# Attention block: the sum over weighted neighbour rows moves from VectorE to TensorE accumulation in PSUM, with the ELU stages re-lagged around it

A Trainium2 kernel in raw Bass, reviewed for correctness before it was run.

## The reference

~~~python
import numpy as np
import jax
import jax.numpy as jnp
def _softmax(x, axis=-1):
    return jax.nn.softmax(x, axis=axis)
def _gelu(x):
    return jax.nn.gelu(x, approximate=True)
def _silu(x):
    return jax.nn.silu(x)
def _sigmoid(x):
    return jax.nn.sigmoid(x)
def _layernorm(x, axis=-1, eps=1e-05):
    m = jnp.mean(x, axis=axis, keepdims=True)
    v = jnp.var(x, axis=axis, keepdims=True)
    return (x - m) / jnp.sqrt(v + eps)
def _scatter_add(tgt, idx, src, axis=0):
    return tgt.at[idx].add(src)
def _segment_sum(src, seg, n):
    return jax.ops.segment_sum(src, seg, n)
kernel_name = 'mk_adj_preln_d2_adj_r2_489404'
def setup_inputs(seed: int=0):
    np.random.seed(seed)
    _w = jnp.asarray
    def _rec_inputs():
        import jax
        import jax.numpy as jnp
        _gk = jax.random.key(seed)
        x = -0.0002928 + 1 * jax.random.normal(jax.random.fold_in(_gk, 1), (8192, 256), jnp.float32)
        _a = jax.random.bernoulli(jax.random.fold_in(_gk, 2), 0.000244141, (8192, 8192))
        adj = _a.astype(jnp.int32)
        return (x, adj)
    x, adj = _rec_inputs()
    def _L0_gnn_setup():
        import jax, jax.numpy as jnp
        import numpy as np
        N = 4096
        D_IN = 256
        D_OUT = 256
        key = jax.random.key(seed)
        k1, k2, k3, k4 = jax.random.split(key, 4)
        node_feats = jax.random.normal(k1, (N, D_IN), dtype=jnp.float32)
        adj_matrix = jax.random.randint(k2, (N, N), 0, 2, dtype=jnp.int32)
        w_self = jax.random.normal(k3, (D_OUT, D_IN), dtype=jnp.float32) * D_IN ** (-0.5)
        w_neigh = jax.random.normal(k4, (D_OUT, D_IN), dtype=jnp.float32) * D_IN ** (-0.5)
        return {'node_feats': node_feats, 'adj_matrix': adj_matrix, 'w_self': w_self, 'w_neigh': w_neigh}
    _L0_gnn_all = _L0_gnn_setup()
    _L0_gnn_in = {k: v for k, v in _L0_gnn_all.items() if k in ('w_self', 'w_neigh')}
    del _L0_gnn_all
    def _L1_gnn_setup():
        import jax, jax.numpy as jnp
        import numpy as np
        NEG_SLOPE = 0.2
        N, IN_DIM, OUT_DIM, N_HEADS = (2048, 256, 256, 4)
        D_K = OUT_DIM // N_HEADS
        key = jax.random.key(seed)
        k1, k2, k3, k4, k5 = jax.random.split(key, 5)
        H = jax.random.normal(k1, (N, IN_DIM), dtype=jnp.float32)
        A = jax.random.randint(k2, (N, N), 0, 2, dtype=jnp.int32)
        W = jax.random.normal(k3, (IN_DIM, OUT_DIM), dtype=jnp.float32) * (1.0 / np.sqrt(IN_DIM))
        a_l = jax.random.normal(k4, (N_HEADS, D_K), dtype=jnp.float32) * 0.1
        a_r = jax.random.normal(k5, (N_HEADS, D_K), dtype=jnp.float32) * 0.1
        return {'H': H, 'A': A, 'W': W, 'a_l': a_l, 'a_r': a_r}
    _L1_gnn_all = _L1_gnn_setup()
    _L1_gnn_in = {k: v for k, v in _L1_gnn_all.items() if k in ('W', 'a_l', 'a_r')}
    del _L1_gnn_all
    return {'x': x, 'adj': adj, 'L0_gnn_w_self': _L0_gnn_in['w_self'], 'L0_gnn_w_neigh': _L0_gnn_in['w_neigh'], 'L1_gnn_W': _L1_gnn_in['W'], 'L1_gnn_a_l': _L1_gnn_in['a_l'], 'L1_gnn_a_r': _L1_gnn_in['a_r']}
def reference(x, adj, L0_gnn_w_self, L0_gnn_w_neigh, L1_gnn_W, L1_gnn_a_l, L1_gnn_a_r):
    import jax
    import jax.numpy as jnp
    def _L0_gnn_ref(node_feats, adj_matrix, w_self, w_neigh):
        import jax, jax.numpy as jnp
        import numpy as np
        N = 4096
        D_IN = 256
        D_OUT = 256
        adj_f = adj_matrix.astype(node_feats.dtype)
        s = adj_f @ node_feats[:, 0]
        has_neigh = jnp.sum(adj_matrix, axis=1) > 0
        s = jnp.where(has_neigh, s, jnp.zeros_like(s))
        neigh_term = s[:, None] * jnp.sum(w_neigh, axis=1)[None, :]
        return jax.nn.relu(node_feats @ w_self.T + neigh_term)
    def _L1_gnn_ref(H, A, W, a_l, a_r):
        import jax, jax.numpy as jnp
        import numpy as np
        NEG_SLOPE = 0.2
        N, IN_DIM, OUT_DIM, N_HEADS = (2048, 256, 256, 4)
        D_K = OUT_DIM // N_HEADS
        n = H.shape[0]
        mask = A + jnp.eye(n, dtype=A.dtype) > 0
        Wh = (H @ W).reshape(n, N_HEADS, D_K)
        sl = jnp.einsum('nhd,hd->nh', Wh, a_l)
        sr = jnp.einsum('nhd,hd->nh', Wh, a_r)
        e = jax.nn.leaky_relu(sl[:, :, None] + sr.T[None, :, :], negative_slope=NEG_SLOPE)
        e = jnp.where(mask[:, None, :], e, -jnp.inf)
        alpha = jnp.nan_to_num(jax.nn.softmax(e, axis=2), nan=0.0)
        out = jnp.einsum('nhm,mhd->nhd', alpha, Wh).reshape(n, OUT_DIM)
        return jax.nn.elu(out)
    h = jnp.maximum(_layernorm(x, axis=-1), 0.0)
    x = x + _L0_gnn_ref(h, adj, L0_gnn_w_self, L0_gnn_w_neigh)
    h = jnp.maximum(_layernorm(x, axis=-1), 0.0)
    x = x + _L1_gnn_ref(h, adj, L1_gnn_W, L1_gnn_a_l, L1_gnn_a_r)
    return x
_drawn_inputs = setup_inputs
def setup_inputs(seed=0):
    import zlib
    import numpy as np
    out = dict(_drawn_inputs(seed))
    spreads = {}
    factors = {'L1_gnn_a_l': 32.675}
    for name, (base, spread) in spreads.items():
        noise = np.random.default_rng([zlib.crc32(name.encode()), seed]).standard_normal(out[name].shape)
        drawn = base * np.exp(spread * noise) if base else spread * noise
        out[name] = jnp.asarray(drawn.astype(out[name].dtype))
    for name, factor in factors.items():
        out[name] = (out[name] * factor).astype(out[name].dtype)
    return out
~~~

## The kernel before

This version passed the check below.

Parts that the change does not touch are left out, as marked.

~~~python
from contextlib import ExitStack
import concourse.bass as bass
from concourse import mybir
F32 = mybir.dt.float32
I32 = mybir.dt.int32
U32 = mybir.dt.uint32
ALU = mybir.AluOpType
ACT = mybir.ActivationFunctionType
AX = mybir.AxisListType
P = 128
EPS = 1e-5
SLOPE = 0.2
RING = 3
PEELED = 3
SENT = 8
SLOTS = 16
NEAR = 8
ALWAYS = 6
CAND = SLOTS + 1
ABSENT = 65536.0
FAR = 1e30
def preln_gnn_gat_kernel(nc, x, adj, w_self, w_neigh, w_gat, a_l, a_r, out):
    N, D = x.shape
    HEADS, DK = a_l.shape
    TILES = N // P
    HALF = N // 2
    DC = D // P
    ROW = D + 2 * HEADS
    SR, SL = D, D + HEADS
    XCH = 8
    ROUNDS = TILES // RING
    assert TILES == RING * ROUNDS + 1 and D == 2 * P and HEADS * DK == D
    SORT, UPD, SCORE, MIX = 4, 2, 4, 4
    KEY0 = HALF - 0.5
    OVF, SORTED = 7, 23
    KEYS = SORTED + SLOTS
    h0_dram = nc.dram_tensor("h0_table", [N, 1], F32, kind="Internal").ap()
    row_dram = nc.dram_tensor("row_table", [N, ROW], F32, kind="Internal").ap()
    x_tiles = x.rearrange("(t p) d -> p t d", p=P)
    with ExitStack() as ctx:
        def sb(name, shape, dt=F32):
            return ctx.enter_context(nc.sbuf_tensor(name, shape, dt))
        def ps(name):
            return ctx.enter_context(nc.psum_tensor(name, [P, 512], F32))
        def sem(name):
            return ctx.enter_context(nc.semaphore(name))
        def ring(name, shape, dt=F32):
            return [sb(f"{name}{i}", shape, dt) for i in range(RING)]
        big = sb("big", [P, 2 * RING * (HALF + SENT)], I32)
        A = [big[:, s * (HALF + SENT):(s + 1) * (HALF + SENT)] for s in range(2 * RING)]
        bigf = big[:].bitcast(F32)
        G = [bigf[:, i * CAND * ROW:(i + 1) * CAND * ROW].rearrange("p (j c) -> p j c", c=ROW) for i in range(RING)]
        at = (2 * RING - 1) * (HALF + SENT)
        w_raw, wn_raw, wneighT = (bigf[:, at + i * DC * D:at + (i + 1) * DC * D].rearrange("p (c d) -> p c d", c=DC)
                                  for i in range(3))
        al_b, ar_b, wa_tmp = (bigf[:, at + (3 * DC + i) * D:at + (3 * DC + i + 1) * D] for i in range(3))
        X = sb("x_rows", [P, TILES, D])
        keys_all = sb("keys_all", [P, TILES, SLOTS])
        stat0 = sb("stat0", [P, TILES, 6])
        mean0 = sb("mean0", [P, TILES])
        rstd0 = sb("rstd0", [P, TILES])
        nmr0 = sb("nmr0", [P, TILES])
        tmp0 = sb("tmp0", [P, TILES])
        h0c = sb("h0_columns", [P, TILES])
        h0r = sb("h0_rows", [TILES, P])
        ident = sb("ident", [P, P])
        ones = sb("ones", [P, P])
        eps = sb("eps", [P, 1])
# ... lines 69 to 141 left out
        def behind(k, r, lag):
            return k + (r - lag) // RING, (r - lag) % RING
        def later_round(k):
            return not isinstance(k, int) or k > 0
        def wait_alone(eng, sem, value):
# ... lines 147 to 149 left out
            eng.wait_ge(sem, value)
        def run(eng, *stages):
            def step(k, r):
                for stage, lag in stages:
# ... lines 154 to 161 left out
            for t in range(RING * ROUNDS, TILES + max(lag for _, lag in stages)):
                step(t // RING, t % RING)
        def x_tile(k, r):
            return X[:, bass.ds(num(k, r), 1), :].rearrange("p a d -> p (a d)")
        with nc.Block() as block:
# ... lines 167 to 184 left out
            def _(pool):
                nc.gpsimd.memset(ident[:], 0.0).then_inc(pool_consts, 1)
                nc.gpsimd.iota(rown[:], [[-P, TILES]], base=0, channel_multiplier=-1,
                               allow_small_or_imprecise_dtypes=True).then_inc(pool_consts, 1)
                nc.gpsimd.iota(mcol[:], [[1, P]], base=0, channel_multiplier=0,
                               allow_small_or_imprecise_dtypes=True).then_inc(pool_consts, 1)
                pool.wait_ge(pool_consts, 3)
                nc.gpsimd.affine_select(out=ident[:], in_=ident[:], compare_op=ALU.not_equal, fill=1.0,
# ... lines 193 to 197 left out
                def ask(r, j, signal):
                    nc.gpsimd.indirect_dma_start(
                        out=h0g[r][:, j:j + 1], out_offset=None, in_=h0_dram[:, :],
                        in_offset=bass.IndirectOffsetOnAxis(ap=nbr[r][:, j:j + 1], axis=0),
                        bounds_check=N - 1, oob_is_err=False).then_inc(signal, 16)
                def gather(k, r):
                    t = num(k, r)
                    wait_alone(pool, sort_step, (t + 1) * SORT)
                    if later_round(k):
                        wait_alone(pool, counted, t - RING + 1)
# ... lines 208 to 230 left out
            def _(dve):
# ... lines 232 to 238 left out
                for c in range(TILES // XCH):
                    dve.wait_ge(x_in[c], 16)
                    for t in range(c * XCH, (c + 1) * XCH):
                        last = nc.vector.bn_stats(stat0[:, t, :], X[:, t, :])
                last.then_inc(stat0_done, 1)
                dve.wait_ge(stat0_done, 1)
                def ln(ins, n):
# ... lines 246 to 257 left out
                ln(nc.vector.tensor_tensor(h0c[:], h0c[:], nmr0[:], ALU.add), 6)
                nc.vector.tensor_scalar(h0c[:], h0c[:], 0.0, None, ALU.max).then_inc(h0_done, 1)
                dve.wait_ge(w_in, 16 * 5)
                dve.wait_ge(consts, 1)
# ... lines 262 to 280 left out
                def sort(k, r):
                    t = num(k, r)
                    def step(ins, n):
                        ins.then_inc(sort_step, 1)
                        if n < SORT:
                            wait_alone(dve, sort_step, t * SORT + n)
                    if later_round(k):
                        wait_alone(dve, keys_kept, t - RING + 1)
# ... lines 289 to 295 left out
                def update(k, r):
                    t = num(k, r)
                    def step(ins, n):
                        ins.then_inc(upd_step, 1)
                        wait_alone(dve, upd_step, t * UPD + n)
                    wait_alone(dve, u_ready, t + 1)
                    step(nc.vector.scalar_tensor_tensor(x_tile(k, r), p_u[r][:, 0:D], 0.0, x_tile(k, r), ALU.max, ALU.add), 1)
# ... lines 303 to 315 left out
            def _(act):
# ... lines 317 to 321 left out
                for i, dst in enumerate((wselfT[:], wneighT)):
                    act.wait_ge(w_turned, i + 1)
                    nc.scalar.copy(dst.rearrange("p c d -> p (c d)"), p_u[i][:]).then_inc(w_copied, 1)
                act.wait_ge(vs_done, 1)
                nc.scalar.copy(vsum[:], p_u[2][:, 0:D]).then_inc(vs_copied, 1)
                act.wait_ge(ln0_step, 3)
                nc.scalar.activation(tmp0[:], tmp0[:], ACT.Sqrt, bias=eps[:], scale=1.0 / D).then_inc(sd0_done, 1)
# ... lines 329 to 332 left out
                def make_keys(k, r):
                    t = num(k, r)
                    act.wait_ge(searched, 2 * t + 2)
                    if later_round(k):
                        act.wait_ge(sort_step, (t - RING + 1) * SORT)
                        act.wait_ge(valid_ready, t - RING + 1)
                    nc.scalar.activation(near_half[r][:], found[r][:, 0:8], ACT.Copy, bias=KEY0, scale=-1.0
# ... lines 340 to 342 left out
                def list_neighbours(k, r):
                    t = num(k, r)
                    act.wait_ge(sort_step, (t + 1) * SORT)
                    if later_round(k):
                        act.wait_ge(h0_near[r], k * 16 * NEAR)
                        act.wait_ge(h0_far, t - RING + 1)
                    sorted_keys = keys[r][:, SORTED:KEYS]
                    nc.scalar.activation(nbr[r][:], sorted_keys, ACT.Copy, bias=KEY0, scale=-1.0).then_inc(nbr_ready, 1)
                    nc.scalar.copy(keys_all[:, bass.ds(t, 1), :].rearrange("p a j -> p (a j)"), sorted_keys
                                   ).then_inc(keys_kept, 1)
                def keep_counts(k, r):
# ... lines 354 to 359 left out
                    act.wait_ge(count_copied, 2 * t + 2)
                    nc.scalar.copy(degree_int[0:1, bass.ds(t, 1)], degree[0:1, bass.ds(t, 1)]).then_inc(degree_ready, 1)
                def first_norm(k, r):
                    t = num(k, r)
                    if later_round(k):
                        wait_alone(act, h_turned, t - RING + 1)
                    nc.scalar.activation(h[r][:], x_tile(k, r), ACT.Relu, bias=nmr0[:, bass.ds(t, 1)],
                                         scale=rstd0[:, bass.ds(t, 1)]).then_inc(h_ready, 1)
                    act.wait_ge(h_turned, t + 1)
                    if later_round(k):
                        act.wait_ge(u_ready, t - RING + 1)
                    nc.scalar.copy(hT[r][:], p_hT[:, 0:D]).then_inc(hT_ready, 1)
                def sum_neighbours(k, r):
# ... lines 373 to 376 left out
                    act.wait_ge(s_summed, t + 1)
                    nc.scalar.activation(sdiag[r][:], ident[:], ACT.Copy, scale=svec[r][:]).then_inc(sdiag_ready, 1)
                def deviation(k, r):
                    act.wait_ge(mv_ready, num(k, r) + 1)
# ... lines 381 to 392 left out
                def write_rows(k, r):
# ... lines 394 to 398 left out
                    act.wait_ge(row_copied, t + 1)
                    act.dma_start(row_dram[bass.ds(t * P, P), :], rows[r][:]).then_inc(row_out[r], 16)
                run(act, (list_neighbours, 1), (keep_counts, 1), (first_norm, 2), (deviation, 3), (second_norm, 4),
                    (write_rows, 4), (sum_neighbours, 2), (make_keys, 0))
# ... lines 403 to 405 left out
            def _(pe):
                pe.wait_ge(w_in, 16 * 5)
                pe.wait_ge(pool_consts, 5)
                for i, raw in enumerate((w_raw, wn_raw)):
                    for c in range(DC):
                        for o in range(DC):
                            at_col = c * D + o * P
                            last = nc.tensor.transpose(p_u[i][:, at_col:at_col + P], raw[:, o, c * P:(c + 1) * P], ident[:])
                    last.then_inc(w_turned, 1)
                pe.wait_ge(w_copied, 2)
                pe.wait_ge(consts, 1)
                for c in range(DC):
                    last = nc.tensor.matmul(p_u[2][:, 0:D], ones[:], wneighT[:, c, :], start=(c == 0), stop=(c == DC - 1))
                last.then_inc(vs_done, 1)
                pe.wait_ge(h0_done, 1)
                nc.tensor.transpose(p_cnt[0:TILES, 0:P], h0c[:], ident[:]).then_inc(h0_turned, 1)
                pe.wait_ge(h0_copied, 1)
                pe.wait_ge(vs_copied, 1)
                pe.wait_ge(wa_step, 4 * DC)
                def count(k, r):
                    t = num(k, r)
                    pe.wait_ge(valid_ready, t + 1)
                    if not (isinstance(t, int) and t == 0):
                        pe.wait_ge(degree_ready, t)
                    nc.tensor.matmul(p_cnt[:, 0:KEYS], ones[:], valid[r][:], start=True, stop=True).then_inc(counted, 1)
                def turn_first(k, r):
                    t = num(k, r)
# ... lines 433 to 435 left out
                    for c in range(DC):
                        last = nc.tensor.transpose(p_hT[:, c * P:(c + 1) * P], h[r][:, c * P:(c + 1) * P], ident[:])
                    last.then_inc(h_turned, 1)
                def first_product(k, r):
                    t = num(k, r)
                    pe.wait_ge(hT_ready, t + 1)
                    if later_round(k):
                        pe.wait_ge(upd_step, (t - RING) * UPD + 1)
                    for c in range(DC):
                        nc.tensor.matmul(p_u[r][:, 0:D], hT[r][:, c * P:(c + 1) * P], wselfT[:, c, :],
                                         start=(c == 0), stop=False)
                    pe.wait_ge(sdiag_ready, t + 1)
                    nc.tensor.matmul(p_u[r][:, 0:D], sdiag[r][:], vsum[:], start=False, stop=True).then_inc(u_ready, 1)
                def table_rows(k, r):
                    t = num(k, r)
# ... lines 451 to 453 left out
                    for c in range(DC):
                        last = nc.tensor.transpose(p_gT[:, c * P:(c + 1) * P], g[r][:, c * P:(c + 1) * P], ident[:])
                    last.then_inc(g_turned, 1)
                    pe.wait_ge(gT_ready, t + 1)
                    if not (isinstance(t, int) and t == 0):
                        pe.wait_ge(row_copied, t)
                    for c in range(DC):
                        last = nc.tensor.matmul(p_row[:, 0:ROW], gT[r][:, c * P:(c + 1) * P], wx[:, c, :],
                                                start=(c == 0), stop=(c == DC - 1))
                    last.then_inc(row_ready, 1)
                run(pe, (count, 1), (turn_first, 2), (table_rows, 4), (first_product, 2))
        tiles_listed, list_step = sem("tiles_listed"), sem("list_step")
# ... lines 466 to 469 left out
        D_STEPS = 7
# ... lines 471 to 481 left out
        with nc.Block() as block:
            @block.sync
            def _(sp):
                def load(i, t):
                    sp.wait_ge(d_free, i + 1)
                    sp.dma_start(x_at(t), x[bass.ds(t * P, P), :]).then_inc(d_in, 16)
                    for s in range(2):
                        sp.dma_start(A[s][:, 0:HALF], adj[bass.ds(t * P, P), s * HALF:(s + 1) * HALF]).then_inc(d_in, 16)
                        sp.dma_start(h0_all[s], h0_dram[s * HALF:(s + 1) * HALF, :].rearrange("n o -> o n")
                                     .broadcast_to([P, HALF])).then_inc(d_in, 16)
                each_dense_tile(sp, load)
            @block.vector
            def _(dve):
# ... lines 495 to 507 left out
                nc.vector.tensor_copy(dense_count[:], dense_sum[:])
                nc.vector.tensor_scalar(dense_tile[:], order[:], -1.0, 0.0, ALU.add, ALU.max).then_inc(tiles_listed, 1)
                dve.sem_inc(d_free, 1)
                def sums(i, t):
# ... lines 512 to 530 left out
            def _(act):
                def norms(i, t):
                    wait_alone(act, d_in, (i + 1) * 16 * 5)
                    nc.scalar.activation(h[0][:], x_at(t), ACT.Relu, bias=nmr0[:, bass.ds(t, 1)],
                                         scale=rstd0[:, bass.ds(t, 1)]).then_inc(d_h, 1)
                    act.wait_ge(d_hT, i + 1)
                    nc.scalar.copy(hT[0][:], p_hT[:, 0:D]).then_inc(d_hT_copied, 1)
# ... lines 538 to 545 left out
                    act.wait_ge(d_row_copied, i + 1)
                    act.dma_start(row_dram[bass.ds(t * P, P), :], rows[0][:]).then_inc(d_out, 16)
                    act.wait_ge(d_out, (i + 1) * 16)
                    act.sem_inc(d_free, 1)
                each_dense_tile(act, norms)
            @block.tensor
            def _(pe):
                def products(i, t):
                    pe.wait_ge(d_h, i + 1)
                    for c in range(DC):
                        last = nc.tensor.transpose(p_hT[:, c * P:(c + 1) * P], h[0][:, c * P:(c + 1) * P], ident[:])
                    last.then_inc(d_hT, 1)
                    pe.wait_ge(d_hT_copied, i + 1)
                    for c in range(DC):
                        last = nc.tensor.matmul(p_u[0][:, 0:D], hT[0][:, c * P:(c + 1) * P], wselfT[:, c, :],
                                                start=(c == 0), stop=(c == DC - 1))
                    last.then_inc(d_u, 1)
                    pe.wait_ge(d_g, i + 1)
                    for c in range(DC):
                        last = nc.tensor.transpose(p_gT[:, c * P:(c + 1) * P], g[0][:, c * P:(c + 1) * P], ident[:])
                    last.then_inc(d_gT, 1)
                    pe.wait_ge(d_gT_copied, i + 1)
                    for c in range(DC):
                        last = nc.tensor.matmul(p_row[:, 0:ROW], gT[0][:, c * P:(c + 1) * P], wx[:, c, :],
                                                start=(c == 0), stop=(c == DC - 1))
                    last.then_inc(d_row, 1)
                each_dense_tile(pe, products)
        tables_ready, table_step = sem("tables_ready"), sem("table_step")
        lists_ready, self_in = sem("lists_ready"), [sem(f"self_in{i}") for i in range(RING)]
        rows_in = [sem(f"rows_in{i}") for i in range(RING)]
        score_step, shifted, exp_done = sem("score_step"), sem("shifted"), sem("exp_done")
        mix_step, mixed, mixed_exp, low_ready = sem("mix_step"), sem("mixed"), sem("mixed_exp"), sem("low_ready")
        res_step, res_ready = sem("res_step"), sem("res_ready")
        res_out = [sem(f"res_out{i}") for i in range(RING)]
        lists, mixv, low, res = nbr, h, y, g
        at = RING * CAND * ROW
        penalty = bigf[:, at:at + TILES * CAND].rearrange("p (t j) -> p t j", j=CAND)
        gone = bigf[:, at + TILES * CAND:at + TILES * (CAND + SLOTS)].rearrange("p (t j) -> p t j", j=SLOTS)
        with nc.Block() as block:
            @block.sync
            def _(sp):
                def own_rows(k, r):
                    t = num(k, r)
                    if later_round(k):
                        sp.wait_ge(mixed, t - RING + 1)
                    sp.dma_start(G[r][:, 0, :], row_dram[bass.ds(t * P, P), :]).then_inc(self_in[r], 16)
                def write(k, r):
                    t = num(k, r)
                    sp.wait_ge(res_ready, t + 1)
                    sp.dma_start(out[bass.ds(t * P, P), :], res[r][:]).then_inc(res_out[r], 16)
                run(sp, (own_rows, 0), (write, 3))
                for r in range(RING):
                    sp.wait_ge(res_out[r], 16 * len(range(r, TILES, RING)))
            @block.gpsimd
            def _(pool):
                pool.wait_ge(tables_ready, 1)
                def ask(r, j, signal):
                    nc.gpsimd.indirect_dma_start(
                        out=G[r][:, j + 1, :], out_offset=None, in_=row_dram[:, :],
                        in_offset=bass.IndirectOffsetOnAxis(ap=lists[r][:, j:j + 1], axis=0),
                        bounds_check=N - 1, oob_is_err=False).then_inc(signal, 16)
                def gather(k, r):
                    t = num(k, r)
                    wait_alone(pool, lists_ready, t + 1)
                    if later_round(k):
                        wait_alone(pool, mixed, t - RING + 1)
                    for j in range(ALWAYS):
                        ask(r, j, rows_in[r])
                    due = pool.value_load(due_int[0:1, bass.ds(t, 1)], min_val=16 * ALWAYS, max_val=16 * SLOTS)
                    with pool.If(due > 16 * ALWAYS):
                        ask(r, ALWAYS, rows_in[r])
                        with pool.If(due > 16 * (ALWAYS + 1)):
                            ask(r, ALWAYS + 1, rows_in[r])
                            with pool.If(due > 16 * (ALWAYS + 2)):
                                ask(r, ALWAYS + 2, rows_in[r])
                                with pool.If(due > 16 * (ALWAYS + 3)):
                                    for j in range(ALWAYS + 3, SLOTS):
                                        ask(r, j, rows_in[r])
                run(pool, (gather, 0))
            @block.scalar
            def _(act):
                def list_rows(k, r):
                    t = num(k, r)
                    if later_round(k):
                        act.wait_ge(mixed, t - RING + 1)
                    nc.scalar.activation(lists[r][:], keys_all[:, bass.ds(t, 1), :].rearrange("p a j -> p (a j)"),
                                         ACT.Copy, bias=KEY0, scale=-1.0).then_inc(lists_ready, 1)
                def exps(k, r):
                    act.wait_ge(shifted, num(k, r) + 1)
                    nc.scalar.activation(pr[r][:], sc[r][:], ACT.Exp).then_inc(exp_done, 1)
                def elu_low(k, r):
                    t = num(k, r)
                    act.wait_ge(mixed, t + 1)
                    if later_round(k):
                        act.wait_ge(res_ready, t - RING + 1)
                    nc.scalar.activation(low[r][:], mixv[r][:], ACT.Exp).then_inc(mixed_exp, 1)
                    act.wait_ge(mixed_exp, t + 1)
                    nc.scalar.activation(low[r][:], low[r][:], ACT.Relu, bias=1.0, scale=-1.0).then_inc(low_ready, 1)
                run(act, (list_rows, 0), (elu_low, 2), (exps, 1))
            @block.vector
            def _(dve):
                def table(ins, n):
                    ins.then_inc(table_step, 1)
                    dve.wait_ge(table_step, n)
                nc.vector.tensor_scalar(due[:], degree[:], float(ALWAYS), 16.0, ALU.max, ALU.mult)
                table(nc.vector.tensor_scalar(due_all[:], degree[:], float(ALWAYS + 3), 16.0 * SLOTS,
                                              ALU.is_gt, ALU.mult), 1)
                nc.vector.tensor_tensor(due_int[:], due[:], due_all[:], ALU.max).then_inc(tables_ready, 1)
                nc.vector.memset(penalty[:, :, 0], 0.0)
                nc.vector.tensor_scalar(gone, keys_all[:], KEY0 + 0.5 - N, -FAR, ALU.is_lt, ALU.mult)
                table(nc.vector.tensor_tensor(penalty[:, :, 1:CAND], keys_all[:],
                                              rown[:].rearrange("p (t o) -> p t o", o=1).broadcast_to([P, TILES, SLOTS]),
                                              ALU.is_equal), 2)
                table(nc.vector.scalar_tensor_tensor(penalty[:, :, 1:CAND], penalty[:, :, 1:CAND], -FAR, gone,
                                                     ALU.mult, ALU.add), 3)
                due_of = [dve.alloc_register(f"due{i}") for i in range(RING)]
                due_total = [dve.alloc_register(f"due_total{i}") for i in range(RING)]
                for r in range(RING):
                    dve.reg_mov(due_total[r], 0)
                def heads(ap, n):
                    return ap.rearrange("p (o h) -> p o h", o=1).broadcast_to([P, n, HEADS])
                def after_score(k, r, n):
                    dve.wait_ge(score_step, num(k, r) * SCORE + n)
                def read_due(k, r):
                    t = num(k, r)
                    dve.reg_mov(due_of[r], dve.value_load(due_int[0:1, bass.ds(t, 1)], min_val=16 * ALWAYS, max_val=16 * SLOTS))
                    dve.reg_add(due_total[r], due_total[r], due_of[r])
                def score(k, r):
                    wait_alone(dve, self_in[r], (k + 1) * 16)
                    dve.wait_ge(rows_in[r], dve.snap(due_total[r]))
                    nc.vector.tensor_tensor(sc[r][:], G[r][:, :, SR:SR + HEADS], heads(G[r][:, 0, SL:SL + HEADS], CAND),
                                            ALU.add).then_inc(score_step, 1)
                def mask(k, r):
                    after_score(k, r, 1)
                    out_of_it = penalty[:, bass.ds(num(k, r), 1), :].rearrange("p a (j o) -> p (a j) o", o=1
                                                                              ).broadcast_to([P, CAND, HEADS])
                    nc.vector.tensor_tensor(sc[r][:], sc[r][:], out_of_it, ALU.add).then_inc(score_step, 1)
                def leaky(k, r):
                    after_score(k, r, 2)
                    nc.vector.scalar_tensor_tensor(sc2[r][:], sc[r][:], SLOPE, sc[r][:], ALU.mult, ALU.max
                                                   ).then_inc(score_step, 1)
                def highest(k, r):
                    after_score(k, r, 3)
                    nc.vector.tensor_reduce(mx[r][:], sc2[r][:].rearrange("p j h -> p h j"), AX.X, ALU.max
                                            ).then_inc(score_step, 1)
                def shift(k, r):
                    after_score(k, r, 4)
                    nc.vector.tensor_tensor(sc[r][:], sc2[r][:], heads(mx[r][:], CAND), ALU.subtract).then_inc(shifted, 1)
                def after_mix(k, r, n):
                    dve.wait_ge(mix_step, num(k, r) * MIX + n)
                def sum_exps(k, r):
                    dve.wait_ge(exp_done, num(k, r) + 1)
                    nc.vector.tensor_reduce(den[r][:], pr[r][:].rearrange("p j h -> p h j"), AX.X, ALU.add
                                            ).then_inc(mix_step, 1)
                def invert(k, r):
                    after_mix(k, r, 1)
                    nc.vector.reciprocal(rden[r][:], den[r][:]).then_inc(mix_step, 1)
                def weights(k, r):
                    after_mix(k, r, 2)
                    nc.vector.tensor_tensor(pr[r][:], pr[r][:], heads(rden[r][:], CAND), ALU.mult).then_inc(mix_step, 1)
                def mix(k, r):
                    def weigh(n):
                        after_mix(k, r, 3)
                        w = pr[r][:, 0:n, :].rearrange("p j (h o) -> p j h o", o=1).broadcast_to([P, n, HEADS, DK])
                        wh = G[r][:, 0:n, 0:D]
                        nc.vector.tensor_tensor(wh.rearrange("p j (h k) -> p j h k", h=HEADS),
                                                wh.rearrange("p j (h k) -> p j h k", h=HEADS), w, ALU.mult
                                                ).then_inc(mix_step, 1)
                        after_mix(k, r, 4)
                        nc.vector.tensor_reduce(mixv[r][:], wh.rearrange("p j d -> p d j"), AX.X, ALU.add
                                                ).then_inc(mixed, 1)
                    filled = dve.snap(due_of[r])
                    with dve.If(filled > 16 * (ALWAYS + 1)):
                        with dve.If(filled > 16 * (ALWAYS + 2)):
                            weigh(CAND)
                        with dve.Else():
                            weigh(ALWAYS + 3)
                    with dve.Else():
                        with dve.If(filled > 16 * ALWAYS):
                            weigh(ALWAYS + 2)
                        with dve.Else():
                            weigh(ALWAYS + 1)
                def add_high(k, r):
                    if later_round(k):
                        dve.wait_ge(res_out[r], k * 16)
                    dve.wait_ge(mixed, num(k, r) + 1)
                    nc.vector.scalar_tensor_tensor(res[r][:], mixv[r][:], 0.0, x_tile(k, r), ALU.max, ALU.add
                                                   ).then_inc(res_step, 1)
                def add_low(k, r):
                    t = num(k, r)
                    dve.wait_ge(res_step, t + 1)
                    dve.wait_ge(low_ready, t + 1)
                    nc.vector.tensor_tensor(res[r][:], res[r][:], low[r][:], ALU.subtract).then_inc(res_ready, 1)
                run(dve, (read_due, 0), (score, 0), (add_high, 1), (mask, 0), (leaky, 0), (highest, 0), (shift, 0),
                    (add_low, 1), (sum_exps, 0), (invert, 0), (weights, 0), (mix, 0))
        e_free, e_in, e_block_in, e_block_free = sem("e_free"), sem("e_in"), sem("e_block_in"), sem("e_block_free")
        e_diag, e_spread, e_args, e_exps, e_turned, e_copied, e_product = (
            sem(f"e_{n}") for n in ("diag", "spread", "args", "exps", "turned", "copied", "product"))
        e_step, e_tile_step, e_low, e_low_exp, e_res, e_out = (
            sem(f"e_{n}") for n in ("step", "tile_step", "low", "low_exp", "res", "out"))
        BLOCKS = HALF // P
        E_STEPS, E_TILE_STEPS = 12, 7
        off = [2 * (HALF + SENT)]
        def take(width):
            off[0] += width
            return bigf[:, off[0] - width:off[0]]
        e_self, e_rows, e_mask, e_neg = take(ROW), take(ROW), take(P), take(P)
        e_dg, e_raw, e_sc, e_p, e_pT = (take(HEADS * P) for _ in range(5))
        e_rel, e_mx, e_bm, e_new, e_dc, e_corr, e_sum, e_l = (take(HEADS) for _ in range(8))
        e_acc, e_lowv = take(D), take(D)
        def per_head(ap):
            return ap.rearrange("p (h m) -> p h m", h=HEADS)
        def over_columns(ap, n):
            return ap.rearrange("p (h o) -> p h o", o=1).broadcast_to([P, HEADS, n])
        def every_head(ap):
            return ap.rearrange("p (o m) -> p o m", o=1).broadcast_to([P, HEADS, P])
        def each_block(eng, i, body):
            for s in range(2):
                with eng.Fori(0, BLOCKS) as b:
                    body((i * 2 + s) * BLOCKS + b, s, b)
        with nc.Block() as block:
            @block.sync
            def _(sp):
                def load(i, t):
                    sp.wait_ge(e_free, i + 1)
                    for s in range(2):
                        sp.dma_start(A[s][:, 0:HALF], adj[bass.ds(t * P, P), s * HALF:(s + 1) * HALF]).then_inc(e_in, 16)
                    sp.dma_start(e_self, row_dram[bass.ds(t * P, P), :]).then_inc(e_in, 16)
                    def block_rows(n, s, b):
                        sp.wait_ge(e_block_free, n + 1)
                        sp.dma_start(e_rows, row_dram[bass.ds(b * P + s * HALF, P), :]).then_inc(e_block_in, 16)
                    each_block(sp, i, block_rows)
                    sp.wait_ge(e_res, i + 1)
                    sp.dma_start(out[bass.ds(t * P, P), :], res[0][:]).then_inc(e_out, 16)
                    sp.wait_ge(e_out, (i + 1) * 16)
                    sp.sem_inc(e_free, 1)
                each_dense_tile(sp, load)
            @block.vector
            def _(dve):
                dve.sem_inc(e_free, 1)
                dve.sem_inc(e_block_free, 1)
                def attend(i, t):
# ... lines 788 to 796 left out
                    def one_block(n, s, b):
# ... lines 798 to 822 left out
                        wait_alone(dve, e_product, n + 1)
                        nc.vector.tensor_tensor(e_acc, e_acc, p_u[2][:, 0:D], ALU.add).then_inc(e_block_free, 1)
                        wait_alone(dve, e_block_free, n + 2)
                        dve.sem_inc(e_step, 1)
# ... lines 827 to 837 left out
            def _(act):
                def exps(i, t):
                    def one_block(n, s, b):
                        act.wait_ge(e_args, n + 1)
                        nc.scalar.activation(e_corr, e_dc, ACT.Exp)
                        nc.scalar.activation(e_p, e_sc, ACT.Exp).then_inc(e_exps, 1)
                        act.wait_ge(e_turned, n + 1)
                        nc.scalar.copy(e_pT, p_u[1][:]).then_inc(e_copied, 1)
                    each_block(act, i, one_block)
                    act.wait_ge(e_low, i + 1)
                    nc.scalar.activation(e_lowv, e_lowv, ACT.Exp).then_inc(e_low_exp, 1)
                each_dense_tile(act, exps)
            @block.tensor
            def _(pe):
                def products(i, t):
                    def one_block(n, s, b):
                        pe.wait_ge(e_diag, n + 1)
                        nc.tensor.matmul(p_u[0][:], ones[:], e_dg, start=True, stop=True).then_inc(e_spread, 1)
                        pe.wait_ge(e_exps, n + 1)
                        for q in range(HEADS):
                            last = nc.tensor.transpose(p_u[1][:, q * P:(q + 1) * P], e_p[:, q * P:(q + 1) * P], ident[:])
                        last.then_inc(e_turned, 1)
                        pe.wait_ge(e_copied, n + 1)
                        for q in range(HEADS):
                            last = nc.tensor.matmul(p_u[2][:, q * DK:(q + 1) * DK], e_pT[:, q * P:(q + 1) * P],
                                                    e_rows[:, q * DK:(q + 1) * DK], start=True, stop=True)
                        last.then_inc(e_product, 1)
                    each_block(pe, i, one_block)
                each_dense_tile(pe, products)
_INS = ["x", "adj", "L0_gnn_w_self", "L0_gnn_w_neigh", "L1_gnn_W", "L1_gnn_a_l", "L1_gnn_a_r"]
def kernel(**inputs):
# ... lines 869 to 874 left out
    for name in _INS:
        a = _np.ascontiguousarray(inputs[name])
        arrays[f"in_{name}_dram"] = a
        args.append(nc.dram_tensor(f"in_{name}_dram", a.shape, _mybir.dt.from_np(a.dtype), kind="ExternalInput").ap())
    args.append(nc.dram_tensor("out_0_dram", inputs["x"].shape, _mybir.dt.float32, kind="ExternalOutput").ap())
# ... lines 880 to 883 left out
~~~

## The change

In the sparse attention pass, VectorE both multiplied the gathered rows by their softmax weights and reduced them over the candidates. The new version keeps the multiply on VectorE and lets the idle TensorE add the weighted rows, using identity matmuls that accumulate into `p_u[r]`. Branches on the tile's gathered count skip rows that were not weighed. The residual add and the ELU read the sum straight from PSUM, and the lags of `elu_low` and `add_low` grow by one step to give TensorE time.

~~~diff
--- before.py
+++ after.py
@@ -29,9 +29,9 @@
     SR, SL = D, D + HEADS
     XCH = 8
     ROUNDS = TILES // RING
     assert TILES == RING * ROUNDS + 1 and D == 2 * P and HEADS * DK == D
-    SORT, UPD, SCORE, MIX = 4, 2, 4, 4
+    SORT, UPD, SCORE, MIX = 4, 2, 4, 3
     KEY0 = HALF - 0.5
     OVF, SORTED = 7, 23
     KEYS = SORTED + SLOTS
     h0_dram = nc.dram_tensor("h0_table", [N, 1], F32, kind="Internal").ap()
@@ -573,12 +573,12 @@
         tables_ready, table_step = sem("tables_ready"), sem("table_step")
         lists_ready, self_in = sem("lists_ready"), [sem(f"self_in{i}") for i in range(RING)]
         rows_in = [sem(f"rows_in{i}") for i in range(RING)]
         score_step, shifted, exp_done = sem("score_step"), sem("shifted"), sem("exp_done")
-        mix_step, mixed, mixed_exp, low_ready = sem("mix_step"), sem("mixed"), sem("mixed_exp"), sem("low_ready")
+        mix_step, weighed, mixed, mixed_exp, low_ready = sem("mix_step"), sem("weighed"), sem("mixed"), sem("mixed_exp"), sem("low_ready")
         res_step, res_ready = sem("res_step"), sem("res_ready")
         res_out = [sem(f"res_out{i}") for i in range(RING)]
-        lists, mixv, low, res = nbr, h, y, g
+        lists, low, res = nbr, y, g
         at = RING * CAND * ROW
         penalty = bigf[:, at:at + TILES * CAND].rearrange("p (t j) -> p t j", j=CAND)
         gone = bigf[:, at + TILES * CAND:at + TILES * (CAND + SLOTS)].rearrange("p (t j) -> p t j", j=SLOTS)
         with nc.Block() as block:
@@ -634,15 +634,15 @@
                     act.wait_ge(shifted, num(k, r) + 1)
                     nc.scalar.activation(pr[r][:], sc[r][:], ACT.Exp).then_inc(exp_done, 1)
                 def elu_low(k, r):
                     t = num(k, r)
-                    act.wait_ge(mixed, t + 1)
+                    act.wait_ge(res_step, t + 1)
                     if later_round(k):
                         act.wait_ge(res_ready, t - RING + 1)
-                    nc.scalar.activation(low[r][:], mixv[r][:], ACT.Exp).then_inc(mixed_exp, 1)
+                    nc.scalar.activation(low[r][:], p_u[r][:, 0:D], ACT.Exp).then_inc(mixed_exp, 1)
                     act.wait_ge(mixed_exp, t + 1)
                     nc.scalar.activation(low[r][:], low[r][:], ACT.Relu, bias=1.0, scale=-1.0).then_inc(low_ready, 1)
-                run(act, (list_rows, 0), (elu_low, 2), (exps, 1))
+                run(act, (list_rows, 0), (elu_low, 3), (exps, 1))
             @block.vector
             def _(dve):
                 def table(ins, n):
                     ins.then_inc(table_step, 1)
@@ -702,43 +702,61 @@
                     nc.vector.reciprocal(rden[r][:], den[r][:]).then_inc(mix_step, 1)
                 def weights(k, r):
                     after_mix(k, r, 2)
                     nc.vector.tensor_tensor(pr[r][:], pr[r][:], heads(rden[r][:], CAND), ALU.mult).then_inc(mix_step, 1)
-                def mix(k, r):
-                    def weigh(n):
+                def weigh(k, r):
+                    def weigh_rows(n):
                         after_mix(k, r, 3)
                         w = pr[r][:, 0:n, :].rearrange("p j (h o) -> p j h o", o=1).broadcast_to([P, n, HEADS, DK])
-                        wh = G[r][:, 0:n, 0:D]
-                        nc.vector.tensor_tensor(wh.rearrange("p j (h k) -> p j h k", h=HEADS),
-                                                wh.rearrange("p j (h k) -> p j h k", h=HEADS), w, ALU.mult
-                                                ).then_inc(mix_step, 1)
-                        after_mix(k, r, 4)
-                        nc.vector.tensor_reduce(mixv[r][:], wh.rearrange("p j d -> p d j"), AX.X, ALU.add
-                                                ).then_inc(mixed, 1)
+                        wh = G[r][:, 0:n, 0:D].rearrange("p j (h k) -> p j h k", h=HEADS)
+                        nc.vector.tensor_tensor(wh, wh, w, ALU.mult).then_inc(weighed, 1)
                     filled = dve.snap(due_of[r])
                     with dve.If(filled > 16 * (ALWAYS + 1)):
                         with dve.If(filled > 16 * (ALWAYS + 2)):
-                            weigh(CAND)
+                            weigh_rows(CAND)
                         with dve.Else():
-                            weigh(ALWAYS + 3)
+                            weigh_rows(ALWAYS + 3)
                     with dve.Else():
                         with dve.If(filled > 16 * ALWAYS):
-                            weigh(ALWAYS + 2)
+                            weigh_rows(ALWAYS + 2)
                         with dve.Else():
-                            weigh(ALWAYS + 1)
+                            weigh_rows(ALWAYS + 1)
                 def add_high(k, r):
                     if later_round(k):
                         dve.wait_ge(res_out[r], k * 16)
                     dve.wait_ge(mixed, num(k, r) + 1)
-                    nc.vector.scalar_tensor_tensor(res[r][:], mixv[r][:], 0.0, x_tile(k, r), ALU.max, ALU.add
+                    nc.vector.scalar_tensor_tensor(res[r][:], p_u[r][:, 0:D], 0.0, x_tile(k, r), ALU.max, ALU.add
                                                    ).then_inc(res_step, 1)
                 def add_low(k, r):
                     t = num(k, r)
                     dve.wait_ge(res_step, t + 1)
                     dve.wait_ge(low_ready, t + 1)
                     nc.vector.tensor_tensor(res[r][:], res[r][:], low[r][:], ALU.subtract).then_inc(res_ready, 1)
-                run(dve, (read_due, 0), (score, 0), (add_high, 1), (mask, 0), (leaky, 0), (highest, 0), (shift, 0),
-                    (add_low, 1), (sum_exps, 0), (invert, 0), (weights, 0), (mix, 0))
+                run(dve, (read_due, 0), (score, 0), (add_low, 2), (mask, 0), (leaky, 0), (highest, 0), (shift, 0),
+                    (add_high, 1), (sum_exps, 0), (invert, 0), (weights, 0), (weigh, 0))
+            @block.tensor
+            def _(pe):
+                def sum_rows(k, r):
+                    t = num(k, r)
+                    def add(j, start=False, stop=False):
+                        return nc.tensor.matmul(p_u[r][:, 0:D], ident[:], G[r][:, j, 0:D], start=start, stop=stop)
+                    filled = pe.value_load(due_int[0:1, bass.ds(t, 1)], min_val=16 * ALWAYS, max_val=16 * SLOTS)
+                    pe.wait_ge(weighed, t + 1)
+                    if later_round(k):
+                        pe.wait_ge(res_ready, t - RING + 1)
+                    add(0, start=True)
+                    with pe.If(filled > 16 * ALWAYS):
+                        add(ALWAYS + 1)
+                        with pe.If(filled > 16 * (ALWAYS + 1)):
+                            add(ALWAYS + 2)
+                            with pe.If(filled > 16 * (ALWAYS + 2)):
+                                for j in range(ALWAYS + 3, CAND):
+                                    add(j)
+                    for j in range(1, ALWAYS + 1):
+                        last = add(j, stop=(j == ALWAYS))
+                    last.then_inc(mixed, 1)
+                pe.wait_ge(tables_ready, 1)
+                run(pe, (sum_rows, 0))
         e_free, e_in, e_block_in, e_block_free = sem("e_free"), sem("e_in"), sem("e_block_in"), sem("e_block_free")
         e_diag, e_spread, e_args, e_exps, e_turned, e_copied, e_product = (
             sem(f"e_{n}") for n in ("diag", "spread", "args", "exps", "turned", "copied", "product"))
         e_step, e_tile_step, e_low, e_low_exp, e_res, e_out = (
~~~

## The check

The check is the build for the chip, then a run in the instruction-level simulator with its race detector on. The run must end, and the outputs must be finite and agree with the reference within bounds. The ways it can end:

A. it passes
B. a data race: two accesses to the same memory (SBUF, PSUM or DRAM) that nothing orders, a PSUM bank conflict among them
C. a semaphore race: a wait that different increments can meet, or an increment or clear that is not ordered with a wait and can change what the wait sees
D. deadlock or hang: instructions wait on each other for ever, whether the build finds the cycle, the simulator stops, or the run times out
E. NaN or inf turns up in an output or on the way
F. wrong values: finite, but they differ from the reference by more than the check allows
G. a read of memory that was never written or still holds another tile's data, or an access out of bounds
H. the build refuses the kernel: no space, an operand or instruction that the hardware rules do not allow, or a check of the builder such as low-precision accumulation
I. the chip stops the program with an error

## The review, before the run

**PSUM `p_u[r]`.** The writer is PE `sum_rows`. The readers are DVE `add_high` and ACT `elu_low`.
- RAW: `add_high` waits `dve.wait_ge(mixed, num(k, r) + 1)`, and the increment sits on the last matmul. PE matmuls complete in program order (Trainium skill, TensorE page), so one increment covers the group.
- DVE against ACT on one bank: simultaneous reads would also collide (Trainium skill, PSUM page). Here `act.wait_ge(res_step, t + 1)` puts the Exp after `add_high` has completed.
- WAR three tiles later: PE waits `res_ready >= t - RING + 1`. That increment is on `add_low`, which waited for both `res_step` and `low_ready`; ACT waited for `mixed_exp` before the Relu. Both reads are therefore finished.
- Different `r` means different full banks. The earlier use of `p_u` is in a previous Block.

**Accumulation group.** `add(0, start=True)` runs unconditionally and first. The conditional adds lie in the middle, and rows 1 to 6 close with `stop`. The same 256 columns are covered each time, and no second group opens in that bank.

**Which rows are summed.** `due_int` can be 96, 112, 128, 144 or 256.
- `weigh` multiplies 7, 8, 9, 17 and 17 rows.
- PE adds 0..6; then 7 above 96; 8 above 112; 9..16 above 128. This gives 7, 8, 9, 17 and 17 rows.
- At 144 only slots 0..8 were gathered, so G rows 10..16 are stale. Their `gone` penalty makes the weight exactly 0, as before. An identity matmul would spread a NaN across partitions, but the old reduce over the same products would already have shown one.

**Buffer G.** PE waits `weighed >= t + 1`. Reloads by SP and Pool wait `mixed >= t - 2`, which now follows PE's last read. DVE's own reads and writes of G precede `weighed`.

**`pr[r]`.** The old reduce waited for the multiply, and that wait is gone. ACT `exps(t)` overwrites `pr[r]` after `shifted(t)`. DVE passed `add_high(t-3)` in step t-2, which waited for `mixed`, hence for `weighed(t-3)`. The order holds.

**`lists`, `low`, `res`.** `lists` is rewritten after `mixed`, which still implies the `rows_in` wait. `low` is rewritten after `res_ready` of the tile before. `res` is guarded by `res_out`.

**Counts.** `mix_step` now gets three increments (sum_exps, invert, weights) and `MIX` is 3, so `t*3 + n` matches. `weighed` gets exactly one per tile in any branch. `mixed`, `res_step` and `res_ready` get one per tile, each from one engine.

**Deadlock, step i.**
- DVE `add_low(i-2)` needs ACT `elu_low(i-2)`, in ACT step i+1. That step first runs `list_rows(i+1)`, needing `mixed >= i-1`: PE tile i-2, weighed in DVE step i-2. `elu_low(i-2)` itself needs `add_high(i-2)` from DVE step i-1. Earlier ACT work needs only `shift(i-1)`. Nothing asks for DVE step i.
- `sum_exps(i)` needs `exps(i)`, later in that ACT step, after `shift(i)`.
- `add_high(i-1)` needs PE tile i-1. PE needs `weigh(i-1)` and `add_low(i-4)`, in DVE steps i-1 and i-2.
- It also needs the write of tile i-4, whose `add_low` was in DVE step i-2.
- Tail: `add_high(63)` is in DVE step 64, `elu_low(63)` in ACT step 66, `add_low(63)` in DVE step 65. ACT step 66 needs nothing from DVE step 65, and `run` extends by the largest lag.

**Build.** `pe.value_load` and nested `pe.If` follow Pool's form, and `pe.wait_ge(tables_ready, 1)` orders the read of `due_int`. The matmul shapes are fp32, K=M=128, N=256, within a bank. `scalar_tensor_tensor` has one PSUM input. `mixv` has no other visible use.

**Numerics.** The identity sum is fp32, and only the addition order changes.

**Least trust:** the lag-2 `add_low` placed before `add_high` in DVE's list, against ACT's lag 3. The step numbers above close it.

A 0.87, B 0.03, C 0.02, D 0.03, E 0.01, F 0.01, G 0.01, H 0.02, I 0.00

Forecast: A

## The result

The version passed the check.

## An earlier try

An earlier version of this change failed with a data race:

~~~text
PsumBankConflict: PSUM bank conflict (core 0): Activation READ(p_u0) and the earlier DVE READ(p_u0) both use PSUM bank 0, partitions 0-31, and nothing orders them: the earlier instruction is DVE instruction #844 and engine Activation is only synchronized with DVE instructions through #843. Two engines may not access one 2048-byte PSUM bank within the same 32-partition quadrant at the same time, reads included and whether or not their bytes overlap (here partitions 0-127 on DVE and 0-127 on Activation): the bank is one single-ported RAM per partition and the hardware does not arbitrate. On trn2 the NEFF runs to completion and NRT reports TRAINIUM_NC_ERROR_TYPE_PSUM_COLLISION (NRT_EXEC_COMPLETED_WITH_ERR, code 1004), a colliding read can return corrupted data and a colliding Activation or DVE write is mostly dropped; measured for every pairing of a PE write, an Activation read or write and a DVE read or write in one block, clean across quadrants and across banks. Order the two with a semaphore wait, or put them on different banks. (neuron-cc's scheduler fences such pairs, in a pass concourse does not run; Tile serializes the accesses to each PSUM bank.)
[cut]
~~~

From that version to this one:

~~~diff
--- before.py
+++ after.py
@@ -629,19 +629,19 @@
                     if later_round(k):
                         act.wait_ge(mixed, t - RING + 1)
                     nc.scalar.activation(lists[r][:], keys_all[:, bass.ds(t, 1), :].rearrange("p a j -> p (a j)"),
                                          ACT.Copy, bias=KEY0, scale=-1.0).then_inc(lists_ready, 1)
                 def exps(k, r):
                     act.wait_ge(shifted, num(k, r) + 1)
                     nc.scalar.activation(pr[r][:], sc[r][:], ACT.Exp).then_inc(exp_done, 1)
                 def elu_low(k, r):
                     t = num(k, r)
-                    act.wait_ge(mixed, t + 1)
+                    act.wait_ge(res_step, t + 1)
                     if later_round(k):
                         act.wait_ge(res_ready, t - RING + 1)
                     nc.scalar.activation(low[r][:], p_u[r][:, 0:D], ACT.Exp).then_inc(mixed_exp, 1)
                     act.wait_ge(mixed_exp, t + 1)
                     nc.scalar.activation(low[r][:], low[r][:], ACT.Relu, bias=1.0, scale=-1.0).then_inc(low_ready, 1)
                 run(act, (list_rows, 0), (elu_low, 3), (exps, 1))
             @block.vector
             def _(dve):
                 def table(ins, n):
~~~

## Why

The version passed. The earlier try differs from it by one printed line, so that pair of versions decides the riskiest place. The other slips below are not run.

**Two readers of one PSUM bank.** `add_high` on VectorE and `elu_low` on ScalarE both read `p_u[r][:, 0:D]`. In the earlier try `elu_low` waited with `act.wait_ge(mixed, t + 1)`, the same event that releases `add_high`, so nothing ordered the two reads. The detector reported "both use PSUM bank 0, partitions 0-31, and nothing orders them". Now `act.wait_ge(res_step, t + 1)` waits for the completion of `add_high`. It also keeps the order after PE, because `add_high` itself waited for `mixed`. In the version before the change the shared operand was `mixv`, in SBUF, where two reads need no order.

**Reuse of `p_u[r]`.** PE waits `pe.wait_ge(res_ready, t - RING + 1)` before `add(0, start=True)`. That count comes from `add_low`, which waited for `res_step` and `low_ready`, so both reads of the previous sum are over. A wait on `res_step` instead would not by itself cover ScalarE's read. In this stage order PE's `weighed` wait would still cover it, because VectorE passes `add_low` of tile t-2, with its `low_ready` wait, before it multiplies tile t (not run).

**One accumulation group.** `add(0, start=True)` and the rows that end in `stop=(j == ALWAYS)` are outside every branch, and the conditional rows lie between them. The last matmul, which carries `mixed`, is therefore always issued. By the Trainium skill's TensorE page, matmuls complete in program order, so this one increment also covers the conditional rows. SP and Pool may then refill `G[r]`.

**Rows weighed against rows summed.** For `due_int` of 96, 112, 128, 144 and 256, `weigh` covers 7, 8, 9, 17 and 17 rows. PE adds row 0, rows 1 to 6, row 7 above 96, row 8 above 112 and rows 9 to 16 above 128, which gives the same counts. One PE threshold off by 16 would add an unweighted row or drop a real one (not run).

**Counts.** `mix_step` has lost the multiply's increment, and `MIX` went from 4 to 3 with it. With `MIX` left at 4, `invert` of tile 1 would wait for 1*4 + 1 = 5 when only 3 + 1 = 4 increments existed, and VectorE would wait on itself for ever (not run). `weighed` gets one increment per tile in every branch.

**`pr[r]`.** The wait after the multiply is gone from VectorE. ScalarE overwrites `pr[r]` for tile t only after `shifted`, and by then VectorE has passed `add_high` of tile t-3. Its `mixed` wait implies that the multiply finished, through PE's `pe.wait_ge(weighed, t + 1)`.

**Order of stages.** In VectorE step i, `add_low` of tile i-2 now stands before `shift` of tile i. It needs `elu_low` of tile i-2, in ScalarE step i+1. That stage needs `add_high` from VectorE step i-1, and its ScalarE predecessors need nothing from VectorE step i. Left at lag 1 in this early position, `add_low` would wait for the `res_step` of an `add_high` later in the same VectorE list, which is a hang (not run).

**Not settled.** The output does not show which counts, and so which PE branches, the run took. Nor does it show whether the change saves time.

## On a chip

On the chip a PSUM collision does not stall: by the Trainium skill's PSUM page the run ends with status 1004, and colliding reads can return wrong data. The added wait is therefore needed there too, and nothing shown is a chip run. Nothing shown says how closely the chip's fp32 identity matmuls match the simulated sums.

## The review in hindsight

The forecast was right. The deciding step was "DVE against ACT on one bank: simultaneous reads would also collide", closed by quoting `act.wait_ge(res_step, t + 1)`. That is exactly the line whose absence made the earlier try fail. The review treated two reads as a conflict instead of looking only for a write.

There is one real gap. The deadlock section leaves out `score`, although its rows now come back only after PE raises `mixed`. The case closes with numbers. In VectorE step i, `score` of tile i needs `own_rows` of tile i, which follows `write` of tile i-4 in SP's order. That write needs `add_low` of tile i-4, in VectorE step i-2. `own_rows` and `gather` also need PE tile i-3, whose `weigh` was in VectorE step i-3. `gather` needs `list_rows` of tile i too, whose ScalarE predecessors need nothing later than `shift` of tile i-2.

## What to carry to other kernels

When a result moves from SBUF to PSUM, list every engine that reads it and order those readers against each other, since reads of one bank and quadrant by two engines count as a conflict. A common wait on the producer does not order them; let the second reader wait on the first reader's own increment. Let the next writer of the bank wait on an event that follows all of the readers.
